# A change to a kernel

A Trainium2 kernel in raw Bass. Each change is traced through the code before it is run; then its result is given, and at the end why.

## The inputs

The reference program's inputs, by name, type and shape:

~~~text
x: float32 [16, 256, 320]
ctx_2048: float32 [16, 256, 512]
fside_S_0: float32 [256]
L0_xattn_Wq: float32 [320, 320]
L0_xattn_Wk: float32 [512, 320]
L0_xattn_Wv: float32 [512, 320]
L0_xattn_Wk_ip: float32 [512, 320]
L0_xattn_Wv_ip: float32 [512, 320]
L0_xattn_Wout: float32 [320, 320]
L0_xattn_bout: float32 [320]
L1_xattn_W_q: float32 [320, 320]
L1_xattn_W_k: float32 [512, 320]
L1_xattn_W_v: float32 [512, 320]
L1_xattn_W_k_ip: float32 [512, 320]
L1_xattn_W_v_ip: float32 [512, 320]
L1_xattn_W_out: float32 [320, 320]
L1_xattn_b_out: float32 [320]
~~~

## The kernel

This version passes the check below. Parts that the changes do not touch are left out, as marked.

~~~python
from contextlib import ExitStack
import concourse.bass as bass
from concourse import mybir
F32 = mybir.dt.float32
F32R = mybir.dt.float32r
I32 = mybir.dt.int32
ALU = mybir.AluOpType
ACT = mybir.ActivationFunctionType
AX = mybir.AxisListType
B, S, C, CD, H, D = 16, 256, 320, 512, 20, 16
T = 256
HG = 4
NGRP = H // HG
SLOT = 32
CK, CC = 112, (0, 112, 208)
TWICE = 3 * CK - C
CO, TWICE_O = (0, 112, 209), 3 * CK - C - 1
MT = [(0, 112), (112, 112), (224, 96)]
OF_GROUP = ((0,), (0, 1), (1,), (1, 2), (2,))
KC = CD // 128
Q_PARTS = (0, 1, 0)
K_PARTS = (0, 0, 1)
KQ, KM = 65, 65
STACKS = 2 * len(Q_PARTS)
LEAD, ROWS = 11, 2
SCALE = float(D) ** -0.5
EPS = 1e-12
ROOT_STEPS, ROOT_SEED = 12, float(0x5f3759df)
NP = 8
S1, G1 = B * H, B * NGRP
T0, T1 = -2 * H, 2 * S1 + 4 * H
NT0, NI0, NV0, TRK0 = 77, T - 77, D + 1, KM + 4
NT, NI, NV, TRK1 = T - 4, 4, D + 6, KM + 2
N2 = NT - 128
NIP = B * NI
NS, NZ = 4, 6
AT0 = dict(q=(-9, -5, -1), k=(-8, -4, 0), spill=(-7, -3, 1), x_in=-22, xts=-14, c_in=-15, cts=-1, tl=2, norm=3, g0=3, tpt=4,
           sem=6, v=(10, 14, 18), xb_in=53, num=44, hst=49, htl=50, om=(63, 66), y=(64, 67), yt=(72, 73), out=69, out_t=74)
AT1 = dict(q=(0, 4, 9), k=(1, 5, 10), spill=(2, 6, 11), x_in=-22, xts=-9, c_in=-15, ctn=-4, cts=-2, v=(6, 8), gr=(12, 13), gl=(13, 14),
           vip_in=38, vip=46, cmb=48, rs=((48, 49, 50, 51, 52, 53), (48, 49, 50, 51, 52, 53)), inv=56, f0=60, f2=61, sub=64, tx=65, sum=68, f1=71,
           ptt=72, hst=(74, 76), htl=(75, 77), om=(78, 82), y=(79, 83), out=84, xb_in=66)
OWN0 = {0: dict(q=(-9, -9, -9), cts=1), B - 3: dict(om=(62, 66), y=(63, 67), out=68, yt=(74, 75), out_t=76),
         B - 2: dict(om=(62, 63), y=(63, 64), out=65, yt=(74, 76), out_t=77),
         B - 1: dict(hst=54, htl=55, om=(62, 74), y=(63, 75), out=76, yt=(76, 78), out_t=79, xb_in=58)}
LATE1 = {B - 3: dict(om=(77, 79), y=(78, 80), out=81),
         B - 2: dict(cmb=46, rs=((46, 47, 48, 49, 50, 51), (46, 47, 48, 49, 50, 51)), inv=52, f0=53, f2=54, sub=55, tx=56, sum=57, f1=58, ptt=59,
                     hst=(60, 62), htl=(61, 63), om=(66, 68), y=(67, 69), out=70, xb_in=62),
         B - 1: dict(cmb=46, rs=((46, 47, 48, 49, 50, 51), (46, 47, 48, 49, 50, 51)), inv=52, f0=52, f2=53, sub=53, tx=53, sum=54, f1=54, ptt=55,
                     hst=(57, 58), htl=(58, 59), om=(59, 60), y=(60, 61), out=(60, 61), xb_in=35)}
NORM, ONCE, VALL_OUT = -9, -17, -6
ROOTS = tuple(range(2 * H, 2 * H + 32, 4))
FILL0, WV0, WO0 = 4 - H, (3 - H, 4 - H), 6
WQ_IN, WQ_HI, WQ_LO = S1 - 39, S1 - 35, S1 - 34
WK_IN, WK_HI, WK_LO = S1 - 38, S1 - 33, S1 - 32
WV_IN, WV_HI, WV_LO = S1 - 28, S1 - 24, S1 - 23
WO_IN, WO_HI, WO_LO = S1 + 35, S1 + 41, (S1 + 43, S1 + 46, S1 + 49)
MASKS_IN, SMALL = S1 - 21, S1 - 19
ONES_OF = (S1 - 18, S1 + 2)
def of0(t, off):
    b, r = divmod(t - off, H)
    return b + 1 if r == 0 and 0 <= b + 1 < B else None
def of1(t, off):
    return of0(t - S1, off)
def at0(t, name, *at):
    for b in range(B):
        off = OWN0.get(b, AT0).get(name, AT0[name])
        for n in at:
            off = off[n]
        if t == off + H * (b - 1):
            return b
    return None
def slot1(b, name, *at):
    off = LATE1.get(b, AT1).get(name, AT1[name])
    for n in at:
        off = off[n]
    return off
def at1(t, name, *at):
    for b in range(B):
        if t - S1 == slot1(b, name, *at) + H * (b - 1):
            return b
    return None
def both(t, off0, off1):
    return fore(of0(t, off0), of1(t, off1))
def fore(b0, b1):
    return [b for b in (b0, None if b1 is None else B + b1) if b is not None]
def due_group(t, off, lo=0, hi=2 * G1):
    g, r = divmod(t - off, HG)
    return g if r == 0 and lo <= g < hi else None
def stacked(b):
    return 16 * STACKS * b + (16 if b > B else 0)
def mrows(g):
    return 16 * (g // 2 + 1)
class Ring:
    def __init__(self, banks):
        self.banks, self.freed, self.until, self.bank = banks, [None] * len(banks), [T0] * len(banks), {}
    def take(self, key, freed, until, among):
        n = min(range(among), key=lambda i: self.until[i])
        free, self.freed[n], self.until[n] = self.freed[n], freed, until
        self.bank[key] = self.banks[n]
        return self.bank[key], free
def product(e, out, pairs):
    for n, (lhs, rhs) in enumerate(pairs):
        ins = e.matmul(out, lhs, rhs, start=(n == 0), stop=(n == len(pairs) - 1))
    return ins
def product3(e, out, lhs, rhs, cut_l, cut_r, chunks):
    return product(e, out, [(cut_l(lhs[i], c), cut_r(rhs[j], c)) for c in range(chunks) for i, j in ((0, 0), (1, 0), (0, 1))])
def semaphores(nc, ctx, names):
    return {n: ctx.enter_context(nc.semaphore("s_" + n)) for n in names.split()}
def whole(w_dr):
    return w_dr.rearrange("(k p) n -> p k n", p=128)
def build(nc, ctx, a, parts_h, sel_h, rows_h, vall, x1, x1_t, out):
    def tiles(stack):
        def sb(name, shape, dt=F32):
            return stack.enter_context(nc.sbuf_tensor(name, shape, dt))
        def pair(name, shape):
            return sb(name + "H", shape, F32R), sb(name + "L", shape, F32R)
        return sb, pair
    with ExitStack() as raw:
        sb, _ = tiles(raw)
        WQR, WKR, WVR, WOR = ([sb(f"{n}R{i}", [128, k, C]) for i in range(2)] for n, k in (("WQ", 3), ("WK", KC), ("WV", KC), ("WO", 3)))
    sb, pair = tiles(ctx)
    WQ, WK, WV, WO = pair("WQ", [128, 3, C]), pair("WK", [128, KC, C]), pair("WV", [128, KC, C]), pair("WO", [128, 3, C])
    IDENT, MASK, HALF = sb("IDENT", [128, 128]), sb("MASK", [128, 2]), sb("HALF", [128, NIP])
    XT, XTS = sb("XT", [128, 3, S]), pair("XTS", [128, 3, S])
    CT, CTS = sb("CT", [128, KC, T]), pair("CTS", [128, KC, T])
    QKF, PARTS = sb("QKF", [128, 3, 2 * S]), sb("PARTS", [128, 3, 2, 2 * S], F32R)
    QS, KS = sb("QS", [TRK0, H, S], F32R), sb("KS", [TRK0, H, T], F32R)
    MX, MN, NH = sb("MX", [128, 2, 2, 2 * HG]), sb("MN", [128, 2, 2, 4 * HG], F32R), sb("NH", [128, 2, 8 * HG])
    P, PVS = sb("P", [128, NP, 2 * S]), sb("PVS", [128, 2 * S])
    HS, HT, XB = sb("HS", [128, 2, C + 1]), pair("HT", [128, 3, S]), sb("XB", [128, 2, C])
    VB = sb("VB", [128, 2, 2, H, SLOT])
    KIP, RN = sb("KIP", [128, 3, NIP]), sb("RN", [128, 2, NIP])
    ZS = [sb(f"ZS{k}", [128, S]) for k in range(3)]
    with ExitStack() as first:
        sb, pair = tiles(first)
        with ExitStack() as raw:
            WVIR = [raw.enter_context(nc.sbuf_tensor(f"WVIR{i}", [128, KC, C], F32)) for i in range(2)]
        WVI = pair("WVI", [128, KC, C])
        VA, TA, ST = sb("VA", [NT0, 2, H, SLOT]), sb("TA", [128, 2, 2 * S]), sb("ST", [128, 2, 2 * S])
        SN, TMP = sb("SN", [128, 2, 2, NI0]), sb("TMP", [128, 2, 2, NI0])
        G0, TP, TPT, TPM = sb("G0", [NT0, T]), sb("TP", [128, 2, NT0]), sb("TPT", [NT0, S]), sb("TPM", [128, 4, 2])
# ... lines 142 to 144 left out
        YT = sb("YT", [128, 3, S])
    with ExitStack() as second:
        sb, pair = tiles(second)
        PH = sb("PH", [128, NS, 2 * S], F32R)
# ... lines 149 to 151 left out
        SC, RZ = sb("SC", [128, 3, 2, 80]), sb("RZ", [128, 2, H])
        sb("in_va", [128, 118])
        VIP = sb("VIP", [80, 2, C + 1])
        PM, ZP = sb("PM", [128, 2, 2 * S]), sb("ZP", [128, 2, 2 * S])
        GH, GL = sb("GH", [128, 2, 3, 128], F32R), sb("GL", [128, 2, 3, 128], F32R)
# ... lines 157 to 159 left out
        PT, FM = sb("PT", [80, S]), sb("FM", [128, 3, 2, H])
    ZS += [PVS[:, S:2 * S]]
    def bank(name):
        return ctx.enter_context(nc.psum_tensor(name, [128, 512], F32))
    NAT = [bank(f"NAT{k}") for k in range(2)]
    TR = [bank(f"TR{k}") for k in range(2)]
    PV = bank("PV")
    ring = Ring([bank(f"MISC{k}") for k in range(2)] + [bank("GP")])
    def gp_bank(s):
        return (NAT + [ring.banks[2]])[max(s - S1 + LEAD, -1) % 3]
    def take(key, freed, t, slots=None):
        return ring.take(key, freed, t + (slots or (1.3 if t < S1 else 0.8)), 3 if t < S1 - 2 else 2)
    flat = P[:, :, :].rearrange("p r n -> p (r n)")
    ki_raw, vi_raw = (flat[:, n:n + KC * C].rearrange("p (k n) -> p k n", n=C) for n in (0, KC * C))
    CIP, SQ = (flat[:, n:n + KC * NIP].rearrange("p (k n) -> p k n", n=NIP) for n in (2 * KC * C, 2 * KC * C + KC * NIP))
    ONES, VALL = flat[:, 3072:3200], flat[0:NIP, 3200:3200 + C]
    q = semaphores(nc, ctx, "w_q w_k w_v w_o w_rest sel x_in c_in xn_in spilled0 spilled1 spilled2 stack0 stack1 stack2 stack3 stack4 "
                   "mrow0 mrow1 mxw0 mxw1 store store_t fill clear clear_q w_hi w_lo xt_hi xt_lo ct_hi ct_lo qk qk_f qk_hi qk_lo "
                   "tl tpm texp tp tpt tpts g0 g0s snm sn stm st vm v nat mx nh nm tr sum exp pv pvs ont on "
                   "rec num hs hst ht_hi ht_lo om y yt yts w_cip w_ip once once_s once_q norm rn vall_out "
                   "sel_h clear1 w1_q w1_k w1_v w1_o w1_m w1_hi w1_lo ready pads vfix gr vc gh gl ctn vip_in vip sc tail ph pm gp zp zs "
                   "cmb xl_in g0z fill0 nrm fu fexp tx ptt pt")
    FILLS = 6
    block = ctx.enter_context(nc.Block())
    XL = XT[:, :, :].rearrange("p c s -> p (c s)")[:, 0:2 * C].rearrange("p (a c) -> p a c", c=C)
    def of_v(b):
        return 3 * min(b, B) + 2 * max(b - B, 0)
    def heads_of(b):
        return ON1[:, b % 2, :, :].rearrange("p a (h s) -> p a h s", s=NV)
    def tr_free(e, s):
        if s >= 2:
            e.wait_ge(q["sum"] if s - 2 < S1 else q["exp"], s - 1)
    def root_step(e, b, n):
        z, y, w = NRM[:, 0, :, :], NRM[:, 1, :, :], NRM[:, 2, :, :]
        if n == 0:
            if b == 0:
                e.wait_ge(q["hs"], B)
                e.wait_ge(q["pv"], G1)
            e.wait_ge(q["on"], G1 + NGRP * (b + 1))
            e.tensor_scalar(z, heads_of(b)[:, :, :, D + 5], 1e-30, None, ALU.max).then_inc(q["nrm"], 1)
            return
# ... lines 201 to 203 left out
        elif n == 2:
            e.tensor_scalar(y.bitcast(I32), w.bitcast(I32), -1.0, ROOT_SEED, ALU.mult, ALU.add).then_inc(q["nrm"], 1)
        elif n % 3 == 0:
            e.tensor_tensor(w, y, z, ALU.mult).then_inc(q["nrm"], 1)
        elif n % 3 == 1:
            e.scalar_tensor_tensor(w, w, -0.5, y, ALU.mult, ALU.mult).then_inc(q["nrm"], 1)
        else:
            e.scalar_tensor_tensor(y, w, 1.5, y, ALU.add, ALU.mult).then_inc(q["nrm"], 1)
    def parts_low(e, b, m):
        mn = MT[m][1]
        e.tensor_tensor(PARTS[0:mn, m, 1, :], QKF[0:mn, m, :], PARTS[0:mn, m, 0, :].bitcast(F32), ALU.subtract).then_inc(q["qk_lo"], 1)
    @block.tensor
    def _(e):
        for t in range(T0, T1):
            for off, lo, hi, width in ((HG + 4, 0, G1, 4), (HG + 5, G1, 2 * G1, 2)):
                g = due_group(t, off, lo, hi)
                if g is not None:
                    k, free = take(("on", g), (q["on"], g + 1), t, 0.5)
                    e.wait_ge(*free)
                    e.wait_ge(q["pvs"], g + 1)
# ... lines 224 to 227 left out
            if b is not None:
                for i in range(2):
# ... lines 230 to 233 left out
                    for c, c0 in enumerate(CO):
                        ins = e.transpose(k[0:CK, c * 128:(c + 1) * 128], HS[:, i, c0:c0 + CK], IDENT[:, :])
                    ins.then_inc(q["hst"], 1)
            b = of0(t, AT0["sem"])
            if b is not None:
# ... lines 239 to 446 left out
            for n, off in enumerate(AT1["v"]):
                b = of1(t, off)
                if b is not None:
# ... lines 450 to 452 left out
                    if b == 0 and n == 0:
                        e.wait_ge(q["w1_lo"], 3)
                    product3(e, k[0:w_n, 0:C], CTS, WV, lambda x, c: x[:, c, t0:t0 + w_n], lambda y, c: y[:, c, :], KC).then_inc(q["vm"], 1)
            for n, off in enumerate(AT1["gr"]):
                b = of1(t, off)
                if b is not None:
                    k, free = take(("gr", b, n), (q["gl"], 3 * b + (2, 3)[n]), t, 1.4)
                    e.wait_ge(*free)
                    if n == 0:
                        product3(e, k[:, 0:T], CTS, CTS, lambda x, c: x[:, c, 0:128], lambda y, c: y[:, c, :], KC).then_inc(q["gr"], 1)
                    else:
                        product3(e, k[0:N2, 0:128], CTS, CTS, lambda x, c: x[:, c, 128:NT], lambda y, c: y[:, c, 128:T], KC).then_inc(q["gr"], 1)
            if t == NORM:
                k, free = take("rnm", (q["rn"], 1), t)
                e.wait_ge(*free)
                e.wait_ge(q["once_q"], 1)
                e.wait_ge(q["fill"], FILLS)
                product(e, k[:, 0:NIP], [(ONES, SQ[:, c, :]) for c in range(KC)]).then_inc(q["norm"], 1)
            if t == ONCE:
                k, free = take("kip", (q["once_s"], 2), t)
                e.wait_ge(*free)
                e.wait_ge(q["w_ip"], 32)
                for m, (m0, mn) in enumerate(MT):
                    ins = product(e, k[0:mn, m * NIP:(m + 1) * NIP], [(ki_raw[:, c, m0:m0 + mn], CIP[:, c, :]) for c in range(KC)])
                ins.then_inc(q["once"], 1)
                k, free = take("vall", (q["once_s"], 3), t)
                e.wait_ge(*free)
                product(e, k[0:NIP, 0:C], [(CIP[:, c, :], vi_raw[:, c, :]) for c in range(KC)]).then_inc(q["once"], 1)
    @block.scalar
    def _(e):
# ... lines 483 to 488 left out
        for t in range(T0, T1):
            s = t + LEAD - 1 - S1
            if 0 <= s < S1:
                b, h = divmod(s, H)
                if s == 0:
                    e.wait_ge(q["pv"], G1 - NGRP)
                if h == 0 and b >= 3:
                    e.wait_ge(q["fu"], 8 * (b - 3) + 2)
                e.wait_ge(q["mx"], S1 + s + 1)
                e.mul(SC[:, b % 3, :, NI * h:NI * h + NI], NAT[s % 2][:, :].rearrange("p (a t) -> p a t", a=2)[:, :, NT:T], SCALE).then_inc(q["sc"], 1)
            g = due_group(t, HG + 4, 0, G1)
            if g is not None:
# ... lines 501 to 504 left out
                e.copy(ON0[:, b % 2, :, :, :].rearrange("p v a (h s) -> p (v a) h s", s=NV0)[:, :, HG * hg:HG * hg + HG, :],
                       ring.bank["on", g][:, :].rearrange("p (v h s) -> p v h s", v=4, s=SLOT)[:, :, :, 0:NV0]).then_inc(q["on"], 1)
            g = due_group(t, HG + 5, G1)
            if g is not None:
# ... lines 509 to 524 left out
            b = of0(t, AT0["sem"])
            if b is not None:
# ... lines 527 to 531 left out
                e.wait_ge(q["stm"], b + 1)
                e.copy(ST[:, b % 2, :], ring.bank["st", b][:, :]).then_inc(q["st"], 1)
            s = t
            if 0 <= s < 2 * S1:
# ... lines 536 to 544 left out
                else:
                    e.wait_ge(q["tr"], s + 1)
                    e.activation(P[:, s % NP, :], TR[s % 2][:, :], ACT.Exp, scale=SCALE).then_inc(q["exp"], 1)
                    if s - S1 >= NS:
                        e.wait_ge(q["gp"], s - S1 - NS + 1)
                        e.wait_ge(q["pm"], s - S1 - NS + 1)
                    e.wait_ge(q["exp"], s + 1)
                    e.copy(PH[:, s % NS, :], P[:, s % NP, :]).then_inc(q["ph"], 1)
            for off, lo, hi, width in ((HG + 1, 0, G1, 2 * S), (HG + 3, G1, 2 * G1, S)):
                g = due_group(t, off, lo, hi)
# ... lines 555 to 557 left out
                    e.wait_ge(q["pv"], g + 1)
                    e.copy(PVS[:, 0:width], PV[:, 0:width]).then_inc(q["pvs"], 1)
            for m in range(3):
                for b in both(t, AT0["k"][m], AT1["k"][m]):
                    mn, k, w = MT[m][1], ring.bank["qk", b, m], S + T if b < B else S + NT
                    if b and m == 0:
                        e.wait_ge(q["qk_lo"], 3 * b)
                        if b <= B:
                            e.wait_ge(q["tl"], b)
                        if b == B:
                            e.wait_ge(q["once_s"], 2)
                    if b:
                        e.wait_ge(q[f"spilled{m}"], 32 * b)
                    e.wait_ge(q["qk"], 3 * b + m + 1)
                    if b < B:
                        e.copy(QKF[0:mn, m, 0:w], k[0:mn, 0:w]).then_inc(q["qk_f"], 1)
                        e.copy(PARTS[0:mn, m, 0, 0:w], k[0:mn, 0:w]).then_inc(q["qk_hi"], 1)
                    else:
                        ip = KIP[0:mn, m, NI * (b - B):NI * (b - B) + NI]
                        e.copy(QKF[0:mn, m, w:S + T], ip)
                        e.copy(QKF[0:mn, m, 0:w], k[0:mn, 0:w])
                        e.copy(PARTS[0:mn, m, 0, w:S + T], ip)
                        e.copy(PARTS[0:mn, m, 0, 0:w], k[0:mn, 0:w]).then_inc(q["qk_hi"], 1)
            b = at1(t, "sub")
            if b is not None:
                if b:
                    e.wait_ge(q["fu"], 8 * b)
                e.wait_ge(q["fu"], 8 * b + 4)
                e.activation(FU[:, 4, :, :], FU[:, 3, :, :], ACT.Exp).then_inc(q["fexp"], 1)
            b = at1(t, "ptt")
            if b is not None:
                if b == 0:
                    e.wait_ge(q["store_t"], 48 * B)
                else:
                    e.wait_ge(q["hst"], 2 * (B + b))
                e.wait_ge(q["ptt"], b + 1)
                e.copy(PT[:, :], ring.bank["ptt", b][0:80, 0:S]).then_inc(q["pt"], 1)
            for i in range(2):
                b = at1(t, "hst", i)
                if b is not None:
                    b += B
                    if b:
                        e.wait_ge(q["om"], 2 * (b - 1) + i + 1)
                    e.wait_ge(q["hst"], 2 * b + i + 1)
                    e.copy(HT[0][0:CK, :, i * 128:(i + 1) * 128],
                           ring.bank["hst", b, i][0:CK, 0:384].rearrange("p (c q) -> p c q", c=3)).then_inc(q["ht_hi"], 1)
            for i in range(2):
                b = at0(t, "yt", i)
                if b is not None:
                    if b and i == 0:
                        e.wait_ge(q["store_t"], 48 * b)
                    e.wait_ge(q["yt"], 2 * b + i + 1)
                    e.copy(YT[0:CK, :, i * 128:(i + 1) * 128],
                           ring.bank["yt", b, i][0:CK, 0:384].rearrange("p (c q) -> p c q", c=3)).then_inc(q["yts"], 1)
            for c in range(3):
                for b in both(t, AT0["xts"] + c, AT1["xts"] + c):
# ... lines 614 to 665 left out
            for n, off in enumerate(AT1["v"]):
                b = of1(t, off)
                if b is not None:
                    w_n = (128, N2)[n]
                    if n == 0:
                        if b < 2:
                            e.wait_ge(q["vfix"], 3 * (b + 1))
                        else:
                            e.wait_ge(q["pv"], G1 + NGRP * (b - 1))
                    e.wait_ge(q["vm"], of_v(B + b) + n + 1)
                    e.copy(VB[0:w_n, b % 2, n, :, 0:D], ring.bank["v", B + b, n][0:w_n, 0:C].rearrange("p (h d) -> p h d", d=D)).then_inc(q["v"], 1)
            for n, off in enumerate(AT1["gr"]):
                b = of1(t, off)
                if b is not None:
                    k, p = ring.bank["gr", b, n], b % 2
                    w_n, c0 = ((128, NT), (N2, N2))[n]
                    if n == 0:
                        if b == 0:
                            e.wait_ge(q["pads"], 4)
                        if b >= 2:
                            e.wait_ge(q["gp"], H * (b - 1))
                    e.wait_ge(q["gr"], 2 * b + n + 1)
                    e.copy(VB[0:w_n, p, n, :, D + 1:D + 5], k[0:w_n, c0:c0 + 4].unsqueeze(1).broadcast_to([w_n, H, 4])).then_inc(q["vc"], 1)
                    if n == 0:
                        e.copy(GH[:, p, 0, :], k[:, 0:128]).then_inc(q["gh"], 1)
                        e.mul(GH[:, p, 1, 0:N2], k[:, 128:NT], 2.0).then_inc(q["gh"], 1)
                    else:
                        e.copy(GH[0:N2, p, 2, 0:N2], k[0:N2, 0:N2]).then_inc(q["gh"], 1)
            if t == WV0[0]:
                e.wait_ge(q["w_v"], 32)
                e.copy(WV[0][:, :, :], WVR[1][:, :, :]).then_inc(q["w_hi"], 1)
            if t == WV0[1]:
                e.copy(WVI[0][:, :, :], WVIR[1][:, :, :]).then_inc(q["w_hi"], 1)
            if t == WO0:
                e.wait_ge(q["clear"], 2)
                e.wait_ge(q["w_o"], 64)
                e.copy(WO[0][0:CK, :, :], WOR[1][0:CK, :, :]).then_inc(q["w_hi"], 1)
            if t == ONCE:
                e.wait_ge(q["once"], 1)
                k = ring.bank["kip"]
                e.copy(KIP[0:112, 0:2, :], k[0:112, 0:2 * NIP].rearrange("p (m n) -> p m n", m=2)).then_inc(q["once_s"], 1)
                e.copy(KIP[0:96, 2, :], k[0:96, 2 * NIP:3 * NIP]).then_inc(q["once_s"], 1)
                e.wait_ge(q["once"], 2)
                e.copy(VALL, ring.bank["vall"][0:NIP, 0:C]).then_inc(q["once_s"], 1)
            if t == WQ_HI:
                e.wait_ge(q["w1_q"], 48)
                e.wait_ge(q["clear1"], 1)
                e.copy(WQ[0][0:CK, :, :], WQR[1][0:CK, :, :]).then_inc(q["w1_hi"], 1)
            if t == WK_HI:
                e.wait_ge(q["w1_k"], 16)
                e.copy(WK[0][:, :, :], WKR[1][:, :, :]).then_inc(q["w1_hi"], 1)
            if t == WV_HI:
                e.wait_ge(q["w1_v"], 16)
                e.copy(WV[0][:, :, :], WVR[1][:, :, :]).then_inc(q["w1_hi"], 1)
            if t == WO_HI:
                e.wait_ge(q["w1_o"], 64)
                e.wait_ge(q["clear1"], 2)
                e.copy(WO[0][0:CK, :, :], WOR[1][0:CK, :, :]).then_inc(q["w1_hi"], 1)
    @block.vector
    def _(e):
        e.memset(WQR[1][0:TWICE, 2, :], 0.0).then_inc(q["clear"], 1)
        e.memset(WOR[1][0:TWICE_O, 2, :], 0.0).then_inc(q["clear"], 1)
        e.wait_ge(q["w_hi"], 1)
        e.tensor_tensor(WQ[1][0:CK, :, :], WQR[1][0:CK, :, :], WQ[0][0:CK, :, :].bitcast(F32), ALU.subtract).then_inc(q["w_lo"], 1)
        for c in range(3):
            e.wait_ge(q["xt_hi"], c + 1)
            e.tensor_tensor(XTS[1][0:CK, c, :], XT[0:CK, c, :], XTS[0][0:CK, c, :].bitcast(F32), ALU.subtract).then_inc(q["xt_lo"], 1)
        e.memset(G0[:, :], 0.0).then_inc(q["g0z"], 1)
        e.memset(KS[0:KQ, :, :].bitcast(F32), 0.0).then_inc(q["clear"], 1)
        for t in range(T0, T1):
# ... lines 736 to 747 left out
                        e.tensor_tensor(GL[:, p, 0, :], k[:, 0:128], GH[:, p, 0, :].bitcast(F32), ALU.subtract).then_inc(q["gl"], 1)
# ... lines 749 to 751 left out
                        e.tensor_tensor(GL[0:N2, p, 2, 0:N2], k[0:N2, 0:N2], GH[0:N2, p, 2, 0:N2].bitcast(F32), ALU.subtract).then_inc(q["gl"], 1)
# ... lines 753 to 769 left out
                    e.tensor_tensor(x[:, i, :], ring.bank["om", b, i][:, 0:C], x[:, i, :], ALU.add).then_inc(q["y"], 1)
# ... lines 771 to 824 left out
            F = [FU[:, k, :, :].rearrange("p a (h n) -> p a h n", n=4) for k in range(5)]
# ... lines 826 to 894 left out
                e.tensor_tensor(ZP[:, s % 2, :], gp_bank(s)[:, :], PM[:, s % 2, :], ALU.mult).then_inc(q["zp"], 1)
# ... lines 896 to 907 left out
            if b is not None:
                if b:
                    e.wait_ge(q["hs"], b)
                e.wait_ge(q["on"], NGRP * (b + 1))
                for v in range(2):
                    e.reciprocal(R1[:, v, :, :], ON0[:, b % 2, v, :, :].rearrange("p a (h s) -> p a h s", s=NV0)[:, :, :, D]).then_inc(q["rec"], 1)
# ... lines 914 to 932 left out
            if t == FILL0:
                e.wait_ge(q["fill0"], 2)
                e.memset(VA[:, :, :, D:D + 1], 1.0).then_inc(q["fill"], 1)
                e.wait_ge(q["w_rest"], 3 * 16)
                e.tensor_copy(VB[:, :, 0, :, D], IPONE[:, :].unsqueeze(1).broadcast_to([128, 2, H])).then_inc(q["fill"], 1)
                e.memset(VB[:, :, 1, :, D:D + 1], 1.0).then_inc(q["fill"], 1)
                e.memset(HS[:, :, C:C + 1], 1.0).then_inc(q["fill"], 1)
                e.memset(ONES, 1.0).then_inc(q["fill"], 1)
                e.memset(HALF[:, :], 0.5).then_inc(q["fill"], 1)
            if t == WV0[0]:
                e.wait_ge(q["w_hi"], 2)
                e.tensor_tensor(WV[1][:, :, :], WVR[1][:, :, :], WV[0][:, :, :].bitcast(F32), ALU.subtract).then_inc(q["w_lo"], 1)
            if t == WV0[1]:
                e.wait_ge(q["w_hi"], 3)
                e.tensor_tensor(WVI[1][:, :, :], WVIR[1][:, :, :], WVI[0][:, :, :].bitcast(F32), ALU.subtract).then_inc(q["w_lo"], 1)
            if t == WO0:
                e.wait_ge(q["w_hi"], 4)
                e.tensor_tensor(WO[1][0:CK, :, :], WOR[1][0:CK, :, :], WO[0][0:CK, :, :].bitcast(F32), ALU.subtract).then_inc(q["w_lo"], 1)
            if t == NORM:
                e.wait_ge(q["norm"], 1)
                e.tensor_copy(RN[:, 0, :], ring.bank["rnm"][:, 0:NIP]).then_inc(q["rn"], 1)
            if t == ROOTS[-1] + 4:
                e.wait_ge(q["once_q"], 1 + len(ROOTS))
                e.tensor_scalar(RN[:, 0, :], RN[:, 1, :], EPS, 2.0, ALU.max, ALU.mult).then_inc(q["rn"], 1)
                e.wait_ge(q["rn"], 2)
                e.reciprocal(RN[:, 1, :], RN[:, 0, :]).then_inc(q["rn"], 1)
            for p, slot in enumerate(ONES_OF):
                if t == slot:
                    e.wait_ge(q["pv"], G1 - NGRP + NGRP * p)
                    e.memset(VB[:, p, 0, :, D:D + 1], 1.0).then_inc(q["vfix"], 1)
                    e.memset(VB[96:128, p, 1, :, 0:D + 1], 0.0).then_inc(q["vfix"], 1)
                    e.wait_ge(q["vfix"], 3 * p + 2)
                    e.memset(VB[96:N2, p, 1, :, D:D + 1], 1.0).then_inc(q["vfix"], 1)
            if t == S1 - LEAD + 1:
                e.wait_ge(q["stm"], B)
                e.wait_ge(q["sn"], B)
                for x in (GH, GL):
                    e.memset(x[:, :, 1, N2:128].bitcast(F32), 0.0).then_inc(q["pads"], 1)
                    e.memset(x[:, :, 2, N2:128].bitcast(F32), 0.0).then_inc(q["pads"], 1)
    @block.gpsimd
    def _(e):
# ... lines 974 to 976 left out
        for t in range(T0, T1):
# ... lines 978 to 986 left out
                e.tensor_tensor(ZS[s % NZ][:, :], ZP[:, s % 2, 0:S], ZP[:, s % 2, S:2 * S], ALU.add).then_inc(q["zs"], 1)
# ... lines 988 to 998 left out
                    e.tensor_tensor(x, x, R1[:, v, :, :].unsqueeze(3).broadcast_to([128, 2, H, D]), ALU.mult).then_inc(q["num"], 1)
# ... lines 1000 to 1025 left out
                e.tensor_tensor(VIP[:, b % 2, 0:C], VIP[:, b % 2, 0:C], VMASK[:, :], ALU.mult).then_inc(q["vip"], 1)
# ... lines 1027 to 1042 left out
                e.tensor_tensor(WQ[1][0:CK, :, :], WQR[1][0:CK, :, :], WQ[0][0:CK, :, :].bitcast(F32), ALU.subtract).then_inc(q["w1_lo"], 1)
            if t == WK_LO:
                e.wait_ge(q["w1_hi"], 2)
                e.tensor_tensor(WK[1][:, :, :], WKR[1][:, :, :], WK[0][:, :, :].bitcast(F32), ALU.subtract).then_inc(q["w1_lo"], 1)
            if t == WV_LO:
                e.wait_ge(q["w1_hi"], 3)
                e.tensor_tensor(WV[1][:, :, :], WVR[1][:, :, :], WV[0][:, :, :].bitcast(F32), ALU.subtract).then_inc(q["w1_lo"], 1)
            for c, slot in enumerate(WO_LO):
                if t == slot:
                    e.wait_ge(q["w1_hi"], 4)
                    e.tensor_tensor(WO[1][0:CK, c, :], WOR[1][0:CK, c, :], WO[0][0:CK, c, :].bitcast(F32), ALU.subtract).then_inc(q["w1_lo"], 1)
            if t == SMALL:
                e.wait_ge(q["vm"], 3 * B)
                e.memset(E21[:, :], 0.0).then_inc(q["ready"], 1)
                e.wait_ge(q["ready"], 1)
                e.memset(E21[:, 21:22], 1.0).then_inc(q["ready"], 1)
            if t == S1 + 3:
                e.wait_ge(q["pv"], G1)
                e.memset(VIP[:, :, C:C + 1], 0.0).then_inc(q["ready"], 1)
    @block.sync
    def _(e):
        def load_x(b):
            for c, c0 in enumerate(CC):
                src = a["x_t"][b, c0:c0 + CK, :] if b < B else x1_t[b - B, c0:c0 + CK, :]
                e.dma_start(XT[0:CK, c, :], src).then_inc(q["x_in"], 16)
        def load_ctx(b):
            e.dma_start(CT[:, :, :], a["ctx_t"][b % B].rearrange("(k q) t -> q k t", q=128)).then_inc(q["c_in"], 16)
        def load_rows(dst, w, sem):
            for c, c0 in enumerate(CC):
                e.dma_start(dst[TWICE * (c // 2):CK, c, :], w[c0 + TWICE * (c // 2):c0 + CK, :]).then_inc(sem, 16)
        def load_out(dst, w, bias, sem):
            for c, c0 in enumerate(CC):
                e.dma_start(dst[TWICE_O * (c // 2):CK - c // 2, c, :], w[c0 + TWICE * (c // 2):c0 + CK, :]).then_inc(sem, 16)
            e.dma_start(dst[CK - 1:CK, 2, :], bias).then_inc(sem, 16)
        def spill(b, m):
            m0, mn = MT[m]
            e.wait_ge(q["qk_lo"], 3 * b + m + 1)
            for i in range(2):
                e.dma_start(parts_h[b % 2, i, :, m0:m0 + mn, :].rearrange("j r t -> r j t"),
                            PARTS[0:mn, m, :, i * S:(i + 1) * S].bitcast(F32)).then_inc(q[f"spilled{m}"], 16)
        def stack(b, hg):
            h0, h1 = HG * hg, HG * hg + HG
            for r in range(len(Q_PARTS)):
                for i, dst, parts in ((0, QS, Q_PARTS), (1, KS, K_PARTS)):
                    e.dma_start(dst[16 * r:16 * r + 16, h0:h1, :].bitcast(F32),
                                parts_h[b % 2, i, parts[r], D * h0:D * h1, :].rearrange("(h d) t -> d h t", d=D)).then_inc(q[f"stack{hg}"], 16)
        load_rows(WQR[1], a["L0_xattn_Wq"], q["w_q"])
        load_x(0)
        load_ctx(0)
# ... lines 1092 to 1095 left out
        e.dma_start(IPONE[:, :], a["ip_rows"]).then_inc(q["w_rest"], 16)
        e.dma_start(sel_h[0:4, :], a["sel0"]).then_inc(q["sel_h"], 16)
        e.dma_start(sel_h[4:6, :], a["sel1"]).then_inc(q["sel_h"], 16)
        e.dma_start(WVR[1][:, :, :], whole(a["L0_xattn_Wv"])).then_inc(q["w_v"], 16)
        e.dma_start(WVIR[1][:, :, :], whole(a["L0_xattn_Wv_ip"])).then_inc(q["w_v"], 16)
# ... lines 1101 to 1105 left out
        load_x(1)
        e.wait_ge(q["sel_h"], 32)
        e.dma_start(KS[KM:TRK0, :, :].bitcast(F32), sel_h[0:4, :].unsqueeze(1).broadcast_to([4, H, T])).then_inc(q["sel"], 16)
        e.wait_ge(q["clear"], 3)
        e.wait_ge(q["clear_q"], 1)
        for t in range(T0, T1):
            g = due_group(t, HG - LEAD + 2)
            if g is not None:
                if g >= 2:
                    e.wait_ge(q[f"mrow{g % 2}"], mrows(g - 2))
                e.wait_ge(q["nm"], g + 1)
                e.dma_start(rows_h[g % 2].rearrange("c (k r) -> k c r", k=4), NH[:, g % 2, :]).then_inc(q[f"mxw{g % 2}"], 16)
            g = due_group(t, HG - LEAD + 2 + ROWS)
            if g is not None:
                hg, n = g % NGRP, 2 if g < G1 else 1
                e.wait_ge(q[f"mxw{g % 2}"], mrows(g))
                e.dma_start(QS[KM:KM + 2 * n, HG * hg:HG * hg + HG, :].bitcast(F32),
                            rows_h[g % 2].rearrange("(part grp c) q -> part grp (c q)", part=2, grp=2)[:, 0:n, :]
                            .rearrange("part grp q -> (part grp) q") if n == 2 else
                            rows_h[g % 2].rearrange("(part grp c) q -> part grp (c q)", part=2, grp=2)[:, 0, :]).then_inc(q[f"mrow{g % 2}"], 16)
            g = due_group(t, -4 * HG)
            if g is not None:
                b, hg = divmod(g, NGRP)
                for m in OF_GROUP[hg]:
                    e.wait_ge(q[f"spilled{m}"], 32 * (b + 1))
                if b:
                    e.wait_ge(q["tr"], HG * (g - NGRP) + HG)
                stack(b, hg)
                if b == B:
                    e.dma_start(KS[KM:TRK1, HG * hg:HG * hg + HG, :].bitcast(F32),
                                sel_h[4:6, :].unsqueeze(1).broadcast_to([2, HG, T])).then_inc(q[f"stack{hg}"], 16)
            for m in range(3):
                for b in both(t, AT0["spill"][m], AT1["spill"][m]):
                    if b >= 2:
                        for hg in (g for g in range(NGRP) if m in OF_GROUP[g]):
                            e.wait_ge(q[f"stack{hg}"], stacked(b - 1))
                    spill(b, m)
            if t == VALL_OUT:
                e.wait_ge(q["once_s"], 3)
                e.dma_start(vall, VALL).then_inc(q["vall_out"], 16)
            b = of1(t, AT1["vip_in"])
            if b is not None:
                if b < 2:
                    e.wait_ge(q["ready"], 3)
                if b:
                    e.wait_ge(q["vip"], b)
                if b >= 2:
                    e.wait_ge(q["hst"], 2 * (B + b - 1))
                e.dma_start(VIP[:, b % 2, 0:C], vall[NI * b:NI * b + NI, :].unsqueeze(0).broadcast_to([H, NI, C])).then_inc(q["vip_in"], 16)
            b = at0(t, "xb_in")
            if b is not None:
                if b:
                    e.wait_ge(q["store"], 16 * b)
                    e.wait_ge(q["yt"], 2 * b)
                e.dma_start(XB[:, :, :], a["x"][b].rearrange("(a q) c -> q a c", q=128)).then_inc(q["xn_in"], 16)
            b = at1(t, "xb_in")
            if b == B - 1:
                e.wait_ge(q["xt_lo"], 3 * 2 * B)
                e.dma_start(XL, x1[b].rearrange("(a q) c -> q a c", q=128)).then_inc(q["xl_in"], 16)
            elif b is not None:
                e.wait_ge(q["store"], 16 * (B + b))
                if b == 0:
                    e.wait_ge(q["yt"], 2 * B)
                e.dma_start(XB[:, :, :], x1[b].rearrange("(a q) c -> q a c", q=128)).then_inc(q["xn_in"], 16)
            b = at0(t, "out")
            if b is not None:
                e.wait_ge(q["y"], 2 * b + 2)
                e.dma_start(x1[b].rearrange("(a q) c -> q a c", q=128), XB[:, :, :]).then_inc(q["store"], 16)
            for i in range(2):
                if t - S1 == slot1(B - 1, "out", i) + H * (B - 2):
# ... lines 1176 to 1191 left out
            if b is not None:
                e.wait_ge(q["xt_lo"], 3 * (B + b))
                e.wait_ge(q["store_t"], 48 * min(b + (12 if b < 4 else 11), B))
                load_x(B + b)
            b = of0(t, AT0["c_in"])
# ... lines 1197 to 1209 left out
            if t == WK_IN:
                e.dma_start(WKR[1][:, :, :], whole(a["L1_xattn_W_k"])).then_inc(q["w1_k"], 16)
            if t == WV_IN:
                e.wait_ge(q["vm"], 3 * B - 2)
                e.dma_start(WVR[1][:, :, :], whole(a["L1_xattn_W_v"])).then_inc(q["w1_v"], 16)
            if t == MASKS_IN:
                e.wait_ge(q["vm"], 3 * B)
                e.dma_start(VMASK[:, :], a["vmask"]).then_inc(q["w1_m"], 16)
            if t == WO_IN:
                e.wait_ge(q["om"], 2 * B)
                load_out(WOR[1], a["L1_xattn_W_out"], a["bias1"], q["w1_o"])
        e.wait_ge(q["store"], 32 * B + 16)
        e.wait_ge(q["store_t"], 48 * B)
        for hg in range(NGRP):
            e.wait_ge(q[f"stack{hg}"], stacked(2 * B))
def program(nc, a, out):
    x1 = nc.dram_tensor("x1", (B, S, C), F32, kind="Internal").ap()
    x1_t = nc.dram_tensor("x1_t", (B, C, S), F32, kind="Internal").ap()
    parts = nc.dram_tensor("qk_parts", (2, 2, 2, C, S), F32, kind="Internal").ap()
    sel = nc.dram_tensor("row_sel", (6, T), F32, kind="Internal").ap()
    rows = nc.dram_tensor("max_rows", (2, 32, 128), F32, kind="Internal").ap()
    vall = nc.dram_tensor("v_ip", (B * 4, C), F32, kind="Internal").ap()
    with ExitStack() as ctx:
        build(nc, ctx, a, parts, sel, rows, vall, x1, x1_t, out)
def kernel(**inputs):
    import numpy as np
    import concourse.bacc as _bacc
    from concourse.bass_utils import run_bass_kernel_spmd as _run
    arr = {k: np.ascontiguousarray(v) for k, v in inputs.items()}
    ctx2048 = arr.pop("ctx_2048")
    arr["x_t"] = np.ascontiguousarray(arr["x"].transpose(0, 2, 1))
    arr["ctx_t"] = np.ascontiguousarray(ctx2048.transpose(0, 2, 1))
    arr["ctx_ip_t"] = np.ascontiguousarray(ctx2048[:, -4:, :].transpose(2, 0, 1).reshape(CD, B * 4))
    arr["bias0"] = np.ascontiguousarray(arr.pop("L0_xattn_bout").reshape(1, C))
    arr["bias1"] = np.ascontiguousarray(arr.pop("L1_xattn_b_out").reshape(1, C))
    arr["ident"] = np.eye(128, dtype=np.float32)
    for n, nt in ((0, 77), (1, T - 4)):
        s = np.zeros((2, 2 - n, T), np.float32)
        s[:, 0, :nt] = 1
        if n == 0:
            s[:, 1, nt:] = 1
        arr[f"sel{n}"] = s.reshape(-1, T)
    arr["ip_rows"] = np.repeat((np.arange(128) >= 77).astype(np.float32)[:, None], H, axis=1)
    arr["mask"] = np.ascontiguousarray(arr.pop("fside_S_0").reshape(2, 128).T)
    arr["vmask"] = (np.arange(80)[:, None] // 4 == np.arange(C)[None, :] // D).astype(np.float32)
    nc = _bacc.Bacc("TRN2", target_bir_lowering=False, num_devices=1)
    arrays, args = {}, {}
    for name, v in arr.items():
        arrays[f"in_{name}"] = v
        args[name] = nc.dram_tensor(f"in_{name}", v.shape, mybir.dt.from_np(v.dtype), kind="ExternalInput").ap()
    out = nc.dram_tensor("out_0", (B, S, C), F32, kind="ExternalOutput").ap()
    program(nc, args, out)
    r = _run(nc, [arrays], core_ids=[0])
    return r.results[0]["out_0"]
~~~

## The check

Each version is built for the chip and then run in the instruction-level simulator with its race detector on. The run must end, and the outputs must be finite and agree with the reference within bounds. A version can fail by a data race, a semaphore race, a deadlock, NaN or inf, wrong values, a read of memory that it has not written, or a refusal by the build. The simulator fills memory that was never written with NaN and refuses most reads of bytes that still belong to an earlier tile.

## Change 1, to the kernel above

~~~diff
--- before.py
+++ after.py
@@ -35,7 +35,7 @@
 NIP = B * NI
 NS, NZ = 4, 6
 AT0 = dict(q=(-9, -5, -1), k=(-8, -4, 0), spill=(-7, -3, 1), x_in=-22, xts=-14, c_in=-15, cts=-1, tl=2, norm=3, g0=3, tpt=4,
-           sem=6, v=(10, 14, 18), xb_in=53, num=44, hst=49, htl=50, om=(63, 66), y=(64, 67), yt=(72, 73), out=69, out_t=74)
+           sem=6, v=(10, 14, 18), xb_in=53, num=44, hst=49, htl=50, om=(64, 67), y=(65, 68), yt=(72, 73), out=69, out_t=74)
 AT1 = dict(q=(0, 4, 9), k=(1, 5, 10), spill=(2, 6, 11), x_in=-22, xts=-9, c_in=-15, ctn=-4, cts=-2, v=(6, 8), gr=(12, 13), gl=(13, 14),
            vip_in=38, vip=46, cmb=48, rs=((48, 49, 50, 51, 52, 53), (48, 49, 50, 51, 52, 53)), inv=56, f0=60, f2=61, sub=64, tx=65, sum=68, f1=71,
            ptt=72, hst=(74, 76), htl=(75, 77), om=(78, 82), y=(79, 83), out=84, xb_in=66)
@@ -108,7 +108,7 @@
     return {n: ctx.enter_context(nc.semaphore("s_" + n)) for n in names.split()}
 def whole(w_dr):
     return w_dr.rearrange("(k p) n -> p k n", p=128)
-def build(nc, ctx, a, parts_h, sel_h, rows_h, vall, x1, x1_t, out):
+def build(nc, ctx, a, parts_h, kip_h, sel_h, rows_h, vall, x1, x1_t, out):
     def tiles(stack):
         def sb(name, shape, dt=F32):
             return stack.enter_context(nc.sbuf_tensor(name, shape, dt))
@@ -129,7 +129,7 @@
     P, PVS = sb("P", [128, NP, 2 * S]), sb("PVS", [128, 2 * S])
     HS, HT, XB = sb("HS", [128, 2, C + 1]), pair("HT", [128, 3, S]), sb("XB", [128, 2, C])
     VB = sb("VB", [128, 2, 2, H, SLOT])
-    KIP, RN = sb("KIP", [128, 3, NIP]), sb("RN", [128, 2, NIP])
+    KIP, RN = sb("KIP", [128, 3, 2, NIP], F32R), sb("RN", [128, 2, NIP])
     ZS = [sb(f"ZS{k}", [128, S]) for k in range(3)]
     with ExitStack() as first:
         sb, pair = tiles(first)
@@ -177,7 +177,7 @@
                    "mrow0 mrow1 mxw0 mxw1 store store_t fill clear clear_q w_hi w_lo xt_hi xt_lo ct_hi ct_lo qk qk_f qk_hi qk_lo "
                    "tl tpm texp tp tpt tpts g0 g0s snm sn stm st vm v nat mx nh nm tr sum exp pv pvs ont on "
                    "rec num hs hst ht_hi ht_lo om y yt yts w_cip w_ip once once_s once_q norm rn vall_out "
-                   "sel_h clear1 w1_q w1_k w1_v w1_o w1_m w1_hi w1_lo ready pads vfix gr vc gh gl ctn vip_in vip sc tail ph pm gp zp zs "
+                   "sel_h clear1 w1_q w1_k w1_v w1_o w1_m w1_hi w1_lo ready pads vfix gr kip_lo kip_out ip_cols vc gh gl ctn vip_in vip sc tail ph pm gp zp zs "
                    "cmb xl_in g0z fill0 nrm fu fexp tx ptt pt")
     FILLS = 6
     block = ctx.enter_context(nc.Block())
@@ -210,8 +210,8 @@
         else:
             e.scalar_tensor_tensor(y, w, 1.5, y, ALU.add, ALU.mult).then_inc(q["nrm"], 1)
     def parts_low(e, b, m):
-        mn = MT[m][1]
-        e.tensor_tensor(PARTS[0:mn, m, 1, :], QKF[0:mn, m, :], PARTS[0:mn, m, 0, :].bitcast(F32), ALU.subtract).then_inc(q["qk_lo"], 1)
+        mn, w = MT[m][1], S + T if b < B else S + NT
+        e.tensor_tensor(PARTS[0:mn, m, 1, 0:w], QKF[0:mn, m, 0:w], PARTS[0:mn, m, 0, 0:w].bitcast(F32), ALU.subtract).then_inc(q["qk_lo"], 1)
     @block.tensor
     def _(e):
         for t in range(T0, T1):
@@ -469,7 +469,7 @@
                 e.wait_ge(q["fill"], FILLS)
                 product(e, k[:, 0:NIP], [(ONES, SQ[:, c, :]) for c in range(KC)]).then_inc(q["norm"], 1)
             if t == ONCE:
-                k, free = take("kip", (q["once_s"], 2), t)
+                k, free = take("kip", (q["kip_lo"], 2), t)
                 e.wait_ge(*free)
                 e.wait_ge(q["w_ip"], 32)
                 for m, (m0, mn) in enumerate(MT):
@@ -564,8 +564,6 @@
                         e.wait_ge(q["qk_lo"], 3 * b)
                         if b <= B:
                             e.wait_ge(q["tl"], b)
-                        if b == B:
-                            e.wait_ge(q["once_s"], 2)
                     if b:
                         e.wait_ge(q[f"spilled{m}"], 32 * b)
                     e.wait_ge(q["qk"], 3 * b + m + 1)
@@ -573,10 +571,7 @@
                         e.copy(QKF[0:mn, m, 0:w], k[0:mn, 0:w]).then_inc(q["qk_f"], 1)
                         e.copy(PARTS[0:mn, m, 0, 0:w], k[0:mn, 0:w]).then_inc(q["qk_hi"], 1)
                     else:
-                        ip = KIP[0:mn, m, NI * (b - B):NI * (b - B) + NI]
-                        e.copy(QKF[0:mn, m, w:S + T], ip)
                         e.copy(QKF[0:mn, m, 0:w], k[0:mn, 0:w])
-                        e.copy(PARTS[0:mn, m, 0, w:S + T], ip)
                         e.copy(PARTS[0:mn, m, 0, 0:w], k[0:mn, 0:w]).then_inc(q["qk_hi"], 1)
             b = at1(t, "sub")
             if b is not None:
@@ -703,8 +698,8 @@
             if t == ONCE:
                 e.wait_ge(q["once"], 1)
                 k = ring.bank["kip"]
-                e.copy(KIP[0:112, 0:2, :], k[0:112, 0:2 * NIP].rearrange("p (m n) -> p m n", m=2)).then_inc(q["once_s"], 1)
-                e.copy(KIP[0:96, 2, :], k[0:96, 2 * NIP:3 * NIP]).then_inc(q["once_s"], 1)
+                e.copy(KIP[0:112, 0:2, 0, :], k[0:112, 0:2 * NIP].rearrange("p (m n) -> p m n", m=2)).then_inc(q["once_s"], 1)
+                e.copy(KIP[0:96, 2, 0, :], k[0:96, 2 * NIP:3 * NIP]).then_inc(q["once_s"], 1)
                 e.wait_ge(q["once"], 2)
                 e.copy(VALL, ring.bank["vall"][0:NIP, 0:C]).then_inc(q["once_s"], 1)
             if t == WQ_HI:
@@ -939,6 +934,13 @@
                 e.memset(HS[:, :, C:C + 1], 1.0).then_inc(q["fill"], 1)
                 e.memset(ONES, 1.0).then_inc(q["fill"], 1)
                 e.memset(HALF[:, :], 0.5).then_inc(q["fill"], 1)
+            if t == ONCE:
+                k = ring.bank["kip"]
+                e.wait_ge(q["once_s"], 2)
+                e.tensor_tensor(KIP[0:112, 0:2, 1, :], k[0:112, 0:2 * NIP].rearrange("p (m n) -> p m n", m=2),
+                                KIP[0:112, 0:2, 0, :].bitcast(F32), ALU.subtract).then_inc(q["kip_lo"], 1)
+                e.tensor_tensor(KIP[0:96, 2, 1, :], k[0:96, 2 * NIP:3 * NIP], KIP[0:96, 2, 0, :].bitcast(F32),
+                                ALU.subtract).then_inc(q["kip_lo"], 1)
             if t == WV0[0]:
                 e.wait_ge(q["w_hi"], 2)
                 e.tensor_tensor(WV[1][:, :, :], WVR[1][:, :, :], WV[0][:, :, :].bitcast(F32), ALU.subtract).then_inc(q["w_lo"], 1)
@@ -1078,8 +1080,9 @@
             m0, mn = MT[m]
             e.wait_ge(q["qk_lo"], 3 * b + m + 1)
             for i in range(2):
-                e.dma_start(parts_h[b % 2, i, :, m0:m0 + mn, :].rearrange("j r t -> r j t"),
-                            PARTS[0:mn, m, :, i * S:(i + 1) * S].bitcast(F32)).then_inc(q[f"spilled{m}"], 16)
+                n = NT if i and b >= B else S
+                e.dma_start(parts_h[b % 2, i, :, m0:m0 + mn, 0:n].rearrange("j r t -> r j t"),
+                            PARTS[0:mn, m, :, i * S:i * S + n].bitcast(F32)).then_inc(q[f"spilled{m}"], 16)
         def stack(b, hg):
             h0, h1 = HG * hg, HG * hg + HG
             for r in range(len(Q_PARTS)):
@@ -1130,10 +1133,19 @@
                     e.wait_ge(q[f"spilled{m}"], 32 * (b + 1))
                 if b:
                     e.wait_ge(q["tr"], HG * (g - NGRP) + HG)
+                if b >= B:
+                    e.wait_ge(q["ip_cols"], 16 * (b - B + 1))
                 stack(b, hg)
                 if b == B:
                     e.dma_start(KS[KM:TRK1, HG * hg:HG * hg + HG, :].bitcast(F32),
                                 sel_h[4:6, :].unsqueeze(1).broadcast_to([2, HG, T])).then_inc(q[f"stack{hg}"], 16)
+            b = of1(t, AT1["spill"][0])
+            if b is not None:
+                if b == 0:
+                    e.wait_ge(q["kip_out"], 48)
+                for hg in range(NGRP):
+                    e.wait_ge(q[f"stack{hg}"], stacked(B + b - 1))
+                e.dma_start(parts_h[b % 2, 1, :, :, NT:T], kip_h[:, :, NI * b:NI * b + NI]).then_inc(q["ip_cols"], 16)
             for m in range(3):
                 for b in both(t, AT0["spill"][m], AT1["spill"][m]):
                     if b >= 2:
@@ -1141,6 +1153,9 @@
                             e.wait_ge(q[f"stack{hg}"], stacked(b - 1))
                     spill(b, m)
             if t == VALL_OUT:
+                e.wait_ge(q["kip_lo"], 2)
+                for m, (m0, mn) in enumerate(MT):
+                    e.dma_start(kip_h[:, m0:m0 + mn, :].rearrange("j r n -> r j n"), KIP[0:mn, m, :, :].bitcast(F32)).then_inc(q["kip_out"], 16)
                 e.wait_ge(q["once_s"], 3)
                 e.dma_start(vall, VALL).then_inc(q["vall_out"], 16)
             b = of1(t, AT1["vip_in"])
@@ -1226,11 +1241,12 @@
     x1 = nc.dram_tensor("x1", (B, S, C), F32, kind="Internal").ap()
     x1_t = nc.dram_tensor("x1_t", (B, C, S), F32, kind="Internal").ap()
     parts = nc.dram_tensor("qk_parts", (2, 2, 2, C, S), F32, kind="Internal").ap()
+    kip = nc.dram_tensor("k_ip", (2, C, B * 4), F32, kind="Internal").ap()
     sel = nc.dram_tensor("row_sel", (6, T), F32, kind="Internal").ap()
     rows = nc.dram_tensor("max_rows", (2, 32, 128), F32, kind="Internal").ap()
     vall = nc.dram_tensor("v_ip", (B * 4, C), F32, kind="Internal").ap()
     with ExitStack() as ctx:
-        build(nc, ctx, a, parts, sel, rows, vall, x1, x1_t, out)
+        build(nc, ctx, a, parts, kip, sel, rows, vall, x1, x1_t, out)
 def kernel(**inputs):
     import numpy as np
     import concourse.bacc as _bacc
~~~

### Trace

1. The hunks in order.
   - AT0: `om` (63,66)→(64,67), `y` (64,67)→(65,68).
   - `build`: takes `kip_h`.
   - `KIP`: [128,3,NIP] F32 becomes [128,3,2,NIP] F32R.
   - Semaphores: `kip_lo`, `kip_out`, `ip_cols` added.
   - `parts_low`: width w.
   - PE: the "kip" bank is freed by `kip_lo` ≥ 2.
   - ScalarE: the `once_s` wait and the two `ip` copies are gone; the `once_s` copies write plane 0.
   - VectorE: two subtracts at ONCE into plane 1.
   - Sync: `spill` stops at NT for layer-1 K, an `ip_cols` wait stands before `stack`, an `ip_cols` DMA is added at spill slot 0, and `KIP` is stored at VALL_OUT.
   - `program`: a DRAM tensor (2,C,64).

2. `om`/`y` shift. Batches 13, 14 and 15 keep their own times through OWN0. For b=12, `om` issues at 64+220=284 and 287, before b=13 at 62+240=302, so the counts stay in order. `out=69` waits `q["y"], 2 * b + 2`, and `y` is at 65 and 68, so the producer comes earlier in program order. `yt` at 72 follows. The next batch's `hst` is at 69, after `om` at 67. `WO_IN` waits `om` ≥ 2B, whose final count is unchanged.

3. Does the shift close a cycle over ring banks? Modulo 20, `om` moves to slots 4 and 7. Slot 4 also holds an "on" take (`due_group` with offset 8 is hit every 4) and probably `tpt`; slot 3 loses one user and slot 6 is no longer shared with `sem`. The consumer `y` stays one slot after `om`. A cycle needs a bank whose release depends on later PE work. The printed release of "on" is the ScalarE copy at the same t. The PE lines for `om` and `tpt` are left out; nothing printed forms a cycle.

4. `KIP` and space. Growth is 3*64*4 = 768 bytes per partition. Named persistent tiles: weights 35840, constants 776, XT to CTS 21504, QKF and PARTS 18432, QS and KS 40960, small 640, P and PVS 18432, HS 2568, HT 6144, XB 2560, VB 10240, KIP 768 (old), RN 512, ZS 3072: 162448. The first-stage tiles that are printed add WVI 10240, VA 5120, TA and ST 8192, SN and TMP 5728, G0 1024, TP/TPT/TPM 1672, YT 3072: 35048. Lines 142 to 144 are omitted; ON0, inferred at 2*2*2*20*17*4 = 10880, and a few hundred bytes for R1 and IPONE bring it near 208.8 thousand. The Trainium skill's SBUF page gives about 208 KiB usable, 212992 bytes. Adding 768 leaves about 3.4 thousand. The exact total cannot be formed, but this estimate fits.

5. Could the larger `KIP` break an overlay? `first` and `second` both start after the persistent tiles, so both move by 768 bytes together. The `WQR`/`WQ` and `WVIR`/`WVI` overlays keep their relative places.

6. ONCE. PE at t=-17 makes the product and increments `once`. ScalarE waits `once` ≥ 1, writes `KIP[0:112, 0:2, 0, :]` and `KIP[0:96, 2, 0, :]`, reaching `once_s` 2. VectorE waits `once_s` ≥ 2, reads the same PSUM bank, one PSUM input and one SBUF input, and writes plane 1. Shapes are 112×2×64 and 96×64 on both sides, all from partition 0. ScalarE's reads are complete by then, and "vall" is in another bank because "kip" raised its bank's `until`. The two engines do not meet in that bank. The next taker waits `kip_lo` 2.

7. Does VectorE block at t=-17 on something that needs VectorE later? In the printed lines ScalarE at -17 first does `WV0[0]`, needing only `w_v` ≥ 32, then ONCE. PE needs `w_ip` 32 and a free bank. The batch-0 `qk` takes are at -9-20=-29 and are consumed by ScalarE at -28, -24, -20; the corresponding spills at -27, -23, -19 need `qk_lo` already. `tl` and `g0` for batch 0 lie at -18 and -17. With three banks, an old `qk` bank or an earlier-released one serves "kip". VectorE's `WV0[0]` and FILL0 work follow ONCE, but the printed `once` chain waits on neither `w_lo` 2 nor `fill`. No cycle appears; the hidden t=-17 lines cannot be checked.

8. Store of `KIP`. At t=-6 sync waits `kip_lo` ≥ 2, which orders plane 1 directly and plane 0 through VectorE's `once_s` wait. Source [mn,2,64] matches `kip_h` viewed as r j n. Rows 0:112, 0:112 and 0:96 are exactly what was written. Three DMAs give 48, and the reader waits `kip_out` ≥ 48, the full count. The DMA page of the skill says only the full count means landed; that holds here.

9. `ip_cols` DMA. `of1(t, 2)` gives b=0 at t=302, b=1 at 322, b=15 at 602. The `stack` of global batch B+b starts at 4*5*(16+b)-16: 304 for b=0, 604 for b=15. So the DMA is issued two slots before its waiter `16 * (b - B + 1)`. Issue comes first on the same queue, so no hang. Each later `ip_cols` DMA follows the wait on the previous one, so increments never mix. Source (2,320,4) equals destination (2,320,4); B is even, so b%2 matches the global parity.

10. WAR on the DRAM buffer. Before overwriting parity b%2, sync waits on all five `stack{hg}` ≥ `stacked(B + b - 1)`, covering batches through B+b-2. For b=0 that is 1440, b=1 1536, b=2 96*17+16=1648, including the extra `KS` DMA. These stacks were issued by t=20(B+b-2), well before 20(B+b)-18, so they can finish. Can batch B+b-1's increments, already issued, meet the wait early? Each was issued after `e.wait_ge(q["tr"], HG * (g - NGRP) + HG)`, so the previous batch's stack data had been consumed by PE. PE's own wait is unprinted, but this is the same evidence the existing spill waits rest on, and the threshold is then already reached.

11. Do spill and `ip_cols` overlap? Layer-1 K spill writes columns 0:252, `ip_cols` writes 252:256, and Q uses index 0: disjoint. Layer-0 full-width spills of the same parity were awaited by `spilled{m}` before their stacks. `stack` awaits both `spilled{m}` and `ip_cols`, so all 256 columns are current.

12. Removed copies. `PARTS` and `QKF` columns 508:512 go stale in layer 1, but spill reads `S:S+252` only. `parts_low` callers are hidden; with a local b it would only read old finite columns. The removed `once_s` wait guarded `KIP` reads that no longer exist. The new low part, PSUM minus rounded high, equals the old difference.

13. Weighing. No fault follows from the printed lines. The riskiest new access is the `ip_cols` write into `parts_h`, closed by the five `stack{hg}` waits before it and `e.wait_ge(q["ip_cols"], 16 * (b - B + 1))` after it. The residual doubts are a bank cycle through VectorE's new wait at -17 and the SBUF margin. The forecast is a pass.

Verdict before the run: it passes the check (chance of passing: 79 in 100).

### Result

The version passed the check.

## Why change 1 passed

A near version failed with a data race:

~~~text
PsumBankConflict: PSUM bank conflict (core 0): DVE READ(GP) and the earlier Activation READ(GP) both use PSUM bank 7, partitions 0-31, and nothing orders them: the earlier instruction is Activation instruction #17 and engine DVE is only synchronized with Activation instructions through #16.
Prior Instruction I-15542 : ACT TensorCopy out=[dt.float32r@KIP_set+256:[[384, 96], [1, 64]]] in=[dt.float32@GP_set+128:[[512, 96], [1, 64]]]  update:S[s_once_s]++1
[cut]
~~~

From that version to this one:

~~~diff
--- before.py
+++ after.py
@@ -937,8 +937,7 @@
             if t == ONCE:
                 k = ring.bank["kip"]
-                e.wait_ge(q["once_s"], 1)
+                e.wait_ge(q["once_s"], 2)
                 e.tensor_tensor(KIP[0:112, 0:2, 1, :], k[0:112, 0:2 * NIP].rearrange("p (m n) -> p m n", m=2),
                                 KIP[0:112, 0:2, 0, :].bitcast(F32), ALU.subtract).then_inc(q["kip_lo"], 1)
-                e.wait_ge(q["once_s"], 2)
                 e.tensor_tensor(KIP[0:96, 2, 1, :], k[0:96, 2 * NIP:3 * NIP], KIP[0:96, 2, 0, :].bitcast(F32),
                                 ALU.subtract).then_inc(q["kip_lo"], 1)
~~~

The easiest place to break was the PSUM bank "kip". ScalarE reads it in two copies, each adding 1 to `once_s`, and VectorE now reads it too. The skill's PSUM page makes any two engines, reads against reads included, collide on one bank and 32-partition quadrant; the checker applies a like rule. Disjoint columns therefore do not help: the second copy reads `k[0:96, 2 * NIP:3 * NIP]`, the first subtract `k[0:112, 0:2 * NIP]`, in the same bank from partition 0.

In this version `e.wait_ge(q["once_s"], 2)` stands before both subtracts, so both ScalarE reads are over. The near version waited for 1 there and for 2 only before the second subtract. Its message names I-15542, 96 partitions from GP+128 into KIP+256, which is the second copy, and says VectorE was synchronized only through Activation #16 while the reader was #17. The VectorE instruction is cut off; it is likely the first subtract, since the second already waited for 2.

Afterwards `take("kip", (q["kip_lo"], 2), t)` makes the bank's next user await both subtracts. In DRAM, the `stack{hg}` waits precede the write of columns 252 to 255 and `ip_cols` precedes `stack`. In the older kernel only ScalarE is printed reading the "kip" product in this bank.

On a chip. No chip run of this version is shown, and a pass in the simulator leaves that open.

The trace in hindsight. The forecast was right. Step 6 decided it: it places both subtracts after `once_s` ≥ 2 and notes that the two engines do not meet in the bank, the fault of the near version. Step 13 instead calls the `ip_cols` write the riskiest access; its ordering also holds, given the unprinted PE wait of step 10. Recounted: growth 768 bytes, slots 302 and 304, thresholds 1440, 1536 and 1648. Step 4 infers ON0's size and totals only the first stage, not the second. Steps 3 and 7 rest on unseen PE and VectorE lines and a guessed bank for "kip"; step 10 on an unprinted PE wait; step 12 on hidden `parts_low` callers. The pass settles the doubts over a bank cycle at -17 and the space for this build.

To carry over. When a second engine starts reading a PSUM bank that another engine reads in several instructions, check that all of those reads in that bank and quadrant are ordered with its own, not merely the one whose result it uses.
